# A change to a kernel

A Trainium2 kernel in raw Bass. Each change is traced through the code before it is run; then its result is given, and at the end why.

## The inputs

From the reference program:

~~~python
kernel_name = 'mk_perceiver_d2_seqx_r8_e46d29'
~~~

The reference program's inputs, by name, type and shape:

~~~text
x: float32 [64, 32, 128]
ctx_1024: float32 [64, 257, 128]
mask_Bx1x1xS2_fk0: float32 [64, 1, 1, 257]
mask_BxS2_bk0: bool [64, 257]
L0_xattn_Wq: float32 [128, 128]
L0_xattn_bq: float32 [128]
L0_xattn_Wk: float32 [128, 128]
L0_xattn_bk: float32 [128]
L0_xattn_Wv: float32 [128, 128]
L0_xattn_bv: float32 [128]
L0_xattn_Wo: float32 [128, 128]
L0_xattn_bo: float32 [128]
L0_attn_Wq: float32 [128, 128]
L0_attn_Wk: float32 [128, 64]
L0_attn_Wv: float32 [128, 64]
L0_attn_memory: float32 [64, 64]
L0_attn_memory_norm: float32 [64]
L0_attn_memory_weight: float32 [1]
L0_ffn_router_w: float32 [128, 8]
L0_ffn_router_b: float32 [8]
L0_ffn_w1: float32 [8, 128, 512]
L0_ffn_b1: float32 [8, 512]
L0_ffn_w2: float32 [8, 512, 128]
L0_ffn_b2: float32 [8, 128]
L1_xattn_Wq: float32 [128, 1024]
L1_xattn_Wkv: float32 [128, 2048]
L1_xattn_Wout: float32 [1024, 128]
L1_xattn_bout: float32 [128]
L1_xattn_g_media: float32 [128]
L1_xattn_b_media: float32 [128]
L1_xattn_g_latent: float32 [128]
L1_xattn_b_latent: float32 [128]
L1_attn_dw_w: float32 [128, 1, 4]
L1_attn_dw_b: float32 [128]
L1_attn_pw_w: float32 [128, 128]
L1_attn_pw_b: float32 [128]
L1_attn_ln1_g: float32 [128]
L1_attn_ln1_b: float32 [128]
L1_attn_f_w: float32 [384, 128]
L1_attn_f_b: float32 [384]
L1_attn_dp_w: float32 [128, 192]
L1_attn_ln2_g: float32 [128]
L1_attn_ln2_b: float32 [128]
L1_attn_mlp_w1: float32 [512, 128]
L1_attn_mlp_b1: float32 [512]
L1_attn_mlp_w2: float32 [128, 512]
L1_attn_mlp_b2: float32 [128]
L1_attn_ln3_g: float32 [128]
L1_attn_ln3_b: float32 [128]
L1_ffn_w_gate: float32 [512, 128]
L1_ffn_w_up: float32 [512, 128]
L1_ffn_w_down: float32 [128, 512]
~~~

## The kernel

This version passes the check below. Parts that the changes do not touch are left out, as marked.

~~~python
import concourse.bass as bass
from concourse import mybir
from contextlib import ExitStack
F32 = mybir.dt.float32
I32 = mybir.dt.int32
BF16 = mybir.dt.bfloat16
ALU = mybir.AluOpType
ACT = mybir.ActivationFunctionType
AXX = mybir.AxisListType.X
BATCH, LAT, D, CTX = 64, 32, 128, 257
TOK = BATCH * LAT
HEADS = 16
CHUNK = 512
NCH = TOK // CHUNK
TILES = TOK // 128
EPS = 1e-5
LOWEST = -3.3895313892515355e38
class Core:
    def __init__(self, nc, ctx):
        self.nc, self.ctx = nc, ctx
        self.bank = ctx.enter_context(nc.psum_tensor("bank", [128, 8, CHUNK], F32))
        self.xT = self.sb("xT", [128, TOK])
        self.yT = self.sb("yT", [128, TOK])
        self.ident = self.sb("ident", [128, 128])
# ... lines 25 to 31 left out
    def sb(self, name, shape, dt=F32, ctx=None):
        return (ctx or self.ctx).enter_context(self.nc.sbuf_tensor(name, shape, dt))
    def sem(self, name):
        return self.ctx.enter_context(self.nc.semaphore(name))
# ... lines 36 to 51 left out
        def sb(prefix, shapes, dt=F32):
            return {n: core.sb(f"{prefix}_{n}", shape, dt) for n, shape in shapes.items()}
# ... lines 54 to 121 left out
def layernorm(core, name, src, dst, gamma=None, beta=None, twice=False, room=None, fetch=None):
    nc = core.nc
    mean, var = core.bank[:, 0:4, :], core.bank[:, 4:8, :]
    with ExitStack() as own:
        sq, rstd = room or [core.sb(f"{name}_{n}", [128, TOK], ctx=own) for n in ("sq", "rstd")]
        mean_ready, centred, squared, var_ready, log_ready, rstd_ready, scaled = core.norm_sems
        before = core.norms * NCH
        core.norms += 1
        spent, spent_sems = core.spent, core.spent_sems
        core.spent, core.spent_sems = ExitStack(), []
# ... lines 132 to 161 left out
        def _(act):
            nc.scalar.preload_act_table_set("natural_log_exp_and_others")
            for s in range(NCH + 1):
# ... lines 165 to 167 left out
                if s >= 1:
                    act.wait_ge(var_ready, before + s)
                    nc.scalar.activation(chunk(rstd, s - 1), var[:, s - 1, :], ACT.Ln, bias=(core.eps_twice if twice else core.eps)[:, 0:1],
                                         scale=1.0 + EPS if twice else 1.0).then_inc(log_ready, 1)
                    act.wait_ge(log_ready, before + s)
                    nc.scalar.activation(chunk(rstd, s - 1), chunk(rstd, s - 1), ACT.Exp, scale=-0.5).then_inc(rstd_ready, 1)
def cross_attention_0(core, t):
    nc = core.nc
    DH, GROUPS, RING = D // HEADS, 4, 4
    QUADS = BATCH // RING
    layernorm(core, "ln0", core.xT, core.yT)
    with ExitStack() as own:
        sb = lambda n, s, dt=F32: core.sb(n, s, dt, own)
        sem = core.stage_sem
        w = core.weights
        wq, wk, wv, wo, bias, bv = (w.a[n] for n in ("wq", "wk", "wv", "wo", "bias", "bv"))
        qT, oT = sb("a_qT", [128, TOK]), sb("a_oT", [128, TOK])
        own_head = sb("a_own_head", [128, 4])
        vl, vlast = sb("a_vl", [BATCH, 128]), sb("a_vlast", [128, BATCH, GROUPS, DH])
        ctT, low = sb("a_ctT", [128, RING, CTX]), sb("a_low", [128, RING, CTX])
        kT, qb = sb("a_kT", [128, 2, CTX]), sb("a_qb", [128, 2, 4, LAT])
        v = sb("a_v", [128, 2, 2, 4, GROUPS, DH + 1])
        P, nmax = sb("a_p", [128, 2, GROUPS, CTX]), sb("a_nmax", [128, 2, GROUPS])
        pT = sb("a_pT", [128, 2, 2, GROUPS, 4, LAT])
        edge = sb("a_edge", [128, 2, GROUPS, DH + 1])
        osum, orecip = sb("a_osum", [128, GROUPS, DH + 1]), sb("a_orecip", [128, GROUPS])
        orow = sb("a_orow", [128, BATCH, GROUPS, DH])
        S = [core.bank[:, g, 0:CTX] for g in range(GROUPS)]
        TP = [core.bank[:, 4 + k, :] for k in range(2)]
        KP, VP = core.bank[:, 6, 0:CTX], core.bank[:, 7, 0:256]
        OP = core.bank[:, 7, 256:256 + GROUPS * (DH + 1)].rearrange("p (g d) -> p g d", g=GROUPS)
        q_made, q_copied, head_step, vl_made, vl_copied = (sem(f"a_{n}") for n in ("q_made", "q_copied", "head_step", "vl_made", "vl_copied"))
        vl_stored, vl_loaded, ones_made = sem("a_vl_stored"), sem("a_vl_loaded"), sem("a_ones_made")
        ct_loaded, low_loaded = ([sem(f"a_{n}_loaded{r}") for r in range(RING)] for n in ("ct", "low"))
        qb_made, k_made, k_copied, v_made, v_copied = (sem(f"a_{n}") for n in ("qb_made", "k_made", "k_copied", "v_made", "v_copied"))
        s_made, masked, exp_made, edge_made = (sem(f"a_{n}") for n in ("s_made", "masked", "exp_made", "edge_made"))
        t_made, t_copied, o_made, o_kept = (sem(f"a_{n}") for n in ("t_made", "t_copied", "o_made", "o_kept"))
        inverted, scaled, turned, out_made = (sem(f"a_{n}") for n in ("inverted", "scaled", "turned", "out_made"))
# ... lines 206 to 234 left out
        with nc.Block() as block:
# ... lines 236 to 267 left out
            def _(pool):
                def queries(i, r, first=False):
# ... lines 270 to 275 left out
                def edges(i, r, first):
# ... lines 277 to 280 left out
                    probs = P[:, r % 2, :, CTX - 1:CTX]
# ... lines 282 to 287 left out
                def body(i, first, last):
                    for r in range(RING):
                        edges(i, r, first)
                        if not (last and r >= 2):
                            queries(i, r + 2)
                peeled(pool, QUADS, body)
            @block.tensor
            def _(pe):
                def keys(i, r, first=False):
# ... lines 297 to 301 left out
                def values(i, r, first=False):
                    n = i * RING + r
                    if not first:
                        pe.wait_ge(o_kept, n - 1)
                    for k in range(2):
                        ins = nc.tensor.matmul(VP[:, 128 * k:128 * k + 128], ctT[:, r % RING, 128 * k:128 * k + 128], wv[:], start=True, stop=True)
                    ins.then_inc(v_made, 1)
                def scores(i, r, first=False):
                    n = i * RING + r
                    pe.wait_ge(k_copied, n + 1)
                    pe.wait_ge(qb_made, n + 1)
                    if not first:
                        pe.wait_ge(masked, n * GROUPS)
                    for g in range(GROUPS):
                        rows = slice(32 * g, 32 * g + 32)
                        nc.tensor.matmul(S[g], qb[rows, r % 2].rearrange("p h q -> p (h q)"), kT[rows, r % 2, :], start=True, stop=True).then_inc(s_made, 1)
                def transposes(i, r, first=False):
                    n = i * RING + r
                    pe.wait_ge(exp_made, (n + 1) * GROUPS)
                    if not first:
                        pe.wait_ge(t_copied, n * 2)
                    for k in range(2):
                        for g in range(GROUPS):
                            ins = nc.tensor.transpose(TP[k][:, 128 * g:128 * g + 128], P[:, r % 2, g, 128 * k:128 * k + 128], core.ident[:])
                        ins.then_inc(t_made, 1)
                def output(i, r, last=False):
                    n = i * RING + r
                    pe.wait_ge(t_copied, (n + 1) * 2)
                    pe.wait_ge(v_copied, n + (1 if last else 2))
                    if last:
                        pe.wait_ge(o_kept, n)
                    for g in range(GROUPS):
                        for k in range(2):
                            for h in range(4):
                                ins = nc.tensor.matmul(OP[32 * h:32 * h + 32, g, :], pT[:, r % 2, k, g, h, :], v[:, r % 2, k, h, g, :],
                                                       start=(k == 0), stop=(k == 1))
                    ins.then_inc(o_made, 1)
                def body(i, first, last):
                    for r in range(RING):
                        if not (last and r == RING - 1):
                            scores(i, r + 1)
                        if not (first and r == 0):
                            output(i, r - 1)
                        if not (last and r >= RING - 2):
                            keys(i, r + 2)
                        transposes(i, r, first and r == 0)
                        if not (last and r == RING - 1):
                            values(i, r + 1, first and r == 0)
# ... lines 350 to 356 left out
            def _(act):
                def exponential(i, r, g):
                    n = i * RING + r
                    act.wait_ge(masked, n * GROUPS + (g + 1))
                    nc.scalar.activation(P[:, r % 2, g, :], P[:, r % 2, g, :], ACT.Exp, bias=nmax[:, r % 2, g:g + 1], scale=-1.0).then_inc(exp_made, 1)
                def transposed(i, r, k, first):
                    n = i * RING + r
                    act.wait_ge(t_made, n * 2 + (k + 1))
                    if not (first and r < 2):
                        act.wait_ge(o_made, n - 1)
                    nc.scalar.activation(pT[:, r % 2, k].rearrange("p g h q -> p (g h q)"), TP[k], ACT.Copy).then_inc(t_copied, 1)
                def body(i, first, last):
                    for r in range(RING):
                        ahead = not (last and r == RING - 1)
                        if ahead:
                            for g in range(2):
                                exponential(i, r + 1, g)
                        for k in range(2):
                            transposed(i, r, k, first)
                        if ahead:
                            for g in range(2, GROUPS):
                                exponential(i, r + 1, g)
                for g in range(GROUPS):
                    exponential(0, 0, g)
                peeled(act, QUADS, body)
            @block.vector
            def _(dve):
                def mask(i, r, first=False):
                    n = i * RING + r
                    dve.wait_ge(low_loaded[r % RING], (i + r // RING) * 16 + 16)
                    if not first:
                        dve.wait_ge(t_made, (n - 1) * 2)
                        dve.wait_ge(edge_made, n - 1)
                    for g in range(GROUPS):
                        dve.wait_ge(s_made, n * GROUPS + (g + 1))
                        nc.vector.nop(nofuse=True)
                        nc.vector.tensor_tensor_reduce(P[:, r % 2, g, :], S[g], low[:, r % RING, :], -1.0, 3.4e38, ALU.add, ALU.min,
                                                       accum_out=nmax[:, r % 2, g:g + 1]).then_inc(masked, 1)
                def keys(i, r, first=False):
                    n = i * RING + r
                    dve.wait_ge(k_made, n + 1)
                    if not first:
                        dve.wait_ge(s_made, (n - 1) * GROUPS)
                    nc.vector.tensor_scalar(kT[:, r % 2, :], KP, bias[:, 1:2], None, ALU.add).then_inc(k_copied, 1)
                def values(i, r, first=False):
                    n = i * RING + r
                    dve.wait_ge(v_made, n + 1)
                    if not first:
                        dve.wait_ge(o_made, n - 1)
                    nc.vector.tensor_tensor(v[:, r % 2, :, :, :, 0:DH].rearrange("p k h g d -> p k (h g) d"), VP.rearrange("p (k h d) -> p k h d", k=2, d=DH),
                                            bv[:].rearrange("p (h d) -> p h d", d=DH).unsqueeze(1).broadcast_to([128, 2, HEADS, DH]), ALU.add).then_inc(v_copied, 1)
                def add_edge(i, r, last=False):
                    n = i * RING + r
                    if last:
                        dve.wait_ge(scaled, n)
                    dve.wait_ge(edge_made, n + 1)
                    dve.wait_ge(o_made, n + 1)
                    nc.vector.tensor_tensor(osum[:], OP, edge[:, r % 2], ALU.add).then_inc(o_kept, 1)
                def divide(i, r):
                    n = i * RING + r
                    dve.wait_ge(o_kept, n + 1)
                    nc.vector.reciprocal(orecip[:], osum[:, :, DH]).then_inc(inverted, 1)
                    dve.wait_ge(inverted, n + 1)
                    nc.vector.tensor_tensor(orow[:, bass.ds(n, 1)].rearrange("p a g d -> p (a g) d"), osum[:, :, 0:DH], orecip[:].unsqueeze(2).broadcast_to([128, GROUPS, DH]), ALU.mult).then_inc(scaled, 1)
                def body(i, first, last):
                    for r in range(RING):
                        if not (last and r == RING - 1):
# ... lines 424 to 426 left out
                        if not (last and r >= RING - 2):
                            keys(i, r + 2)
                        if not (first and r == 0):
                            divide(i, r - 1)
                        if not (last and r == RING - 1):
                            values(i, r + 1, first and r == 0)
                keys(0, 0, True)
                keys(0, 1, True)
                dve.wait_ge(ones_made, 1)
                values(0, 0, True)
                mask(0, 0, True)
                peeled(dve, QUADS, body)
                add_edge(QUADS, -1, True)
                divide(QUADS, -1)
        with nc.Block() as block:
            @block.vector
            def _(dve):
                for c in range(NCH):
                    nc.vector.transpose(chunk(oT, c), chunk(orow[:].rearrange("p b g d -> p (b g d)"), c)).then_inc(turned, 1)
                for c in range(NCH):
                    dve.wait_ge(out_made, c + 1)
                    nc.vector.scalar_tensor_tensor(chunk(core.xT, c), core.bank[:, c, :], bias[:, 3:4], chunk(core.xT, c),
                                                   ALU.add, ALU.add)
            @block.tensor
            def _(pe):
                for c in range(NCH):
                    pe.wait_ge(turned, c + 1)
                    nc.tensor.matmul(core.bank[:, c, :], wo[:], chunk(oT, c), start=True, stop=True).then_inc(out_made, 1)
def memory_attention_0(core, t):
    nc = core.nc
    DH, KV = 8, 64
    GROUPS = BATCH // 4
    layernorm(core, "ln1", core.xT, core.yT)
    with ExitStack() as own:
        sb = lambda n, s, dt=F32: core.sb(n, s, dt, own)
        sem = core.sem
        wq, wk, wv, mem, norm_col, gate = (core.weights.b[n] for n in ("wq", "wk", "wv", "mem", "norm_col", "gate"))
        w_loaded = core.weights.b_loaded
        norm = sb("b_norm", [128, 2])
# ... lines 466 to 472 stand in the diff
            @block.gpsimd
            def _(pool):
                step = 0
                def select(m, base, pattern, by):
                    nonlocal step
                    pool.wait_ge(mask_step, step)
                    nc.gpsimd.affine_select(out=m, in_=m, compare_op=ALU.is_ge, fill=0.0, base=base, pattern=pattern,
                                            channel_multiplier=by).then_inc(mask_step, 1)
# ... lines 481 to 487 stand in the diff
                                        pattern=[[-2, TILES], [-1, 2], [0, KV]], channel_multiplier=1).then_inc(mask_step, 1)
                step += 1
                for g in range(4):
# ... lines 491 to 498 stand in the diff
                for n, w in enumerate((wq, wk)):
                    for c in range(NCH):
                        nc.tensor.matmul(core.bank[:, n * NCH + c, :], w[:], chunk(core.yT, c), start=True, stop=True).then_inc(q_made, 1)
            @block.vector
            def _(dve):
                nc.vector.memset(norm[:], 0.0).then_inc(gate_step, 1)
                nc.vector.memset(gate[:, 1:2], 0.0).then_inc(gate_step, 1)
                dve.wait_ge(w_loaded, 128)
                dve.wait_ge(gate_step, 2)
                for r in range(2):
                    rows = slice(KV * r, KV * r + KV)
                    nc.vector.tensor_copy(norm[rows, r:r + 1], norm_col[rows, :])
                for n, dst in enumerate((qT, kT)):
                    for c in range(NCH):
                        dve.wait_ge(q_made, n * NCH + c + 1)
                        nc.vector.tensor_copy(chunk(dst, c), core.bank[:, n * NCH + c, :]).then_inc(q_copied, 1)
# ... lines 515 to 517 left out
                nc.vector.reciprocal(gate[:, 2:3], gate[:, 2:3]).then_inc(gate_step, 1)
                dve.wait_ge(gate_step, 5)
                nc.vector.tensor_scalar(gate[:, 3:4], gate[:, 2:3], -1.0, 1.0, ALU.mult, ALU.add)
            @block.scalar
            def _(act):
                act.wait_ge(w_loaded, 128)
                act.wait_ge(gate_step, 2)
                nc.scalar.activation(gate[:, 1:2], gate[:, 0:1], ACT.Exp, scale=-1.0).then_inc(gate_step, 1)
        with ExitStack() as loop:
            sb = lambda n, s, dt=F32: core.sb(n, s, dt, loop)
# ... lines 528 to 547 stand in the diff
            block = loop.enter_context(nc.Block())
            def due(n, delay):
                c, rest = divmod(n - delay, STEP)
                return c if rest == 0 and 0 <= c < NCH else None
            @block.gpsimd
            def _(pool):
                def body(i, first, last):
                    for j in range(2):
                        n = i * 2 + j
                        if not first:
                            pool.wait_ge(s_made, n - 1)
# ... lines 559 to 612 stand in the diff
                            ins = nc.tensor.matmul(DEN[:, 2 * m:2 * m + 2], high[:, 512 * c + 128 * m:512 * c + 128 * m + 128], norm[:], start=True, stop=True)
                        ins.then_inc(num_made, 1)
                    c = due(n, 3)
# ... lines 616 to 683 stand in the diff
                        act.wait_ge(elu_made, c + 1)
                        nc.scalar.activation(chunk(low, c), NUM, ACT.Copy).then_inc(num_kept, 1)
                    c = due(n, 4)
                    if c is not None:
                        act.wait_ge(turned, c + 1)
# ... lines 689 to 741 stand in the diff
                        nc.vector.tensor_scalar(chunk(low, c), chunk(qT, c), 0.0, None, ALU.min).then_inc(clipped, 1)
                    c = due(n, 1)
                    if c is not None:
                        dve.wait_ge(relu_made, c + 1)
                        dve.wait_ge(expd, c + 1)
                        nc.vector.scalar_tensor_tensor(chunk(high, c), chunk(low, c), -1.0, chunk(high, c), ALU.add, ALU.add).then_inc(elu_made, 1)
                    c = due(n, 3)
                    if c is not None:
                        dve.wait_ge(num_made, c + 1)
# ... lines 751 to 757 stand in the diff
                        nc.vector.tensor_tensor(chunk(low, c), chunk(low, c), SPREAD, ALU.mult).then_inc(weighed, 1)
# ... lines 759 to 785 stand in the diff
    def __init__(self, core, own):
        sb = lambda n, s, dt=F32: core.sb(n, s, dt, own)
        self.keyT = sb("x_keyT", [128, BATCH, CTX + LAT])
        self.affine = sb("x_affine", [128, 5])
        self.media, self.blank = sb("x_media", [128, 2, 128]), sb("x_blank", [128, 128])
        self.blank_made, self.blank_stored = core.sem("x_blank_made"), core.sem("x_blank_stored")
        self.wqk, self.wvo = sb("x_wqk", [128, HEADS, 128]), sb("x_wvo", [128, HEADS, 128])
        self.mask8, self.low = sb("x_mask8", [BATCH, CTX + LAT], mybir.dt.uint8), sb("x_low", [BATCH, CTX + LAT])
        self.low_dram = core.nc.dram_tensor("mask1_low", (BATCH, CTX + LAT), F32, kind="Internal").ap()
# ... lines 795 to 803 left out
def experts_0(core, t, cx):
    nc = core.nc
    E, HID, KCH, CHOICES = 8, 512, 4, 2
# ... lines 807 to 812 left out
    HEAD = 64
    BIG, BELOW_HALF = 1.5 * 2.0 ** 23, -255.0 / 512
    with ExitStack() as own:
        sb = lambda n, s, dt=F32: core.sb(n, s, dt, own)
# ... lines 817 to 833 left out
        taken = 44 * (CTX + LAT)
# ... lines 835 to 847 left out
        best, top, pick = (scratch(TILES) for _ in range(3))
        chosen, weighed = scratch(CHOICES * TILES, E), scratch(CHOICES * TILES, E)
        whole, parts128, ones, before = (scratch(128) for _ in range(4))
# ... lines 851 to 857 left out
        assert taken <= BATCH * (CTX + LAT)
        at_row = core.yT[:].bitcast(BF16).rearrange("p (n r) -> p n r", r=128)
        wide = lambda v: v.unsqueeze(2).broadcast_to([128, TILES, E])
# ... lines 861 to 872 left out
        def fetch(sp):
# ... lines 874 to 877 left out
            sp.dma_start(cx.media[:].rearrange("p n d -> p (n d)"), t["L1_xattn_media"].broadcast_to([128, 256])).then_inc(affine_loaded, 16)
# ... lines 879 to 881 left out
        sem = core.stage_sem
# ... lines 883 to 888 left out
        top_made, exp_made, gates_made, diagonals = (sem(f"c_{n}") for n in ("top_made", "exp_made", "gates_made", "diagonals"))
# ... lines 890 to 893 left out
        measured, summed, logged, rooted, centred, turned, kept = (
# ... lines 895 to 897 left out
        UP, Y, XT, TC = ([core.bank[:, 2 * n + r, :] for r in range(2)] for n in range(4))
# ... lines 899 to 975 left out
        def _(pe):
# ... lines 977 to 1045 left out
            for s in range(SLOTS + 1):
                if s % 4 == 0 and s < SLOTS:
                    _, values = nc.values_load_multi_w_load_instructions(weight_at[0:1, s:s + 4], engines=(mybir.EngineType.PE,), min_val=0, max_val=(E - 1) * WIDTH)
# ... lines 1049 to 1067 left out
        def _(act):
            def keep_product(n):
                dst, scale = ((cx.wqk, HEAD ** -0.5), (cx.wvo, 1.0))[n]
# ... lines 1071 to 1094 left out
            def keep_keys(u):
                act.wait_ge(turned, u + 1)
                if u == LAST:
                    keys, src = cx.keyT[:, :, CTX + LAT - 1], TC[u % 2][:, 0:BATCH]
                else:
                    keys = cx.keyT[:, 4 * (u // 2):4 * (u // 2) + 4, 128 * (u % 2):128 * (u % 2) + 128].rearrange("p b (r k) -> p b r k", r=4)
# ... lines 1101 to 1123 left out
        def _(dve):
# ... lines 1125 to 1151 left out
            def normalise(u):
                rows, tiles = rows_of(u)
                at = slot_of(u)
                dve.wait_ge(rooted, u + 1)
                for m in range(tiles):
                    ins = v.tensor_scalar(ct[0:rows, at, m, :], ct[0:rows, at, m, :], moments[0:rows, at, m, 0:1], rstd[0:rows, at, m:m + 1],
                                          ALU.subtract, ALU.mult)
                ins.then_inc(centred, 1)
# ... lines 1160 to 1223 left out
            def load_places(s):
                _, values = nc.values_load_multi_w_load_instructions(weight_at[0:1, s:s + 4], engines=(mybir.EngineType.DVE,), min_val=0, max_val=(E - 1) * WIDTH)
# ... lines 1226 to 1251 left out
def cross_attention_1(core, t, cx):
    nc = core.nc
    KEYS, BLOCKS = CTX + LAT, 10
    GROUPS = 4
# ... lines 1256 to 1259 left out
        sb = lambda n, s, dt=F32: core.sb(n, s, dt, own)
        sem = core.stage_sem
# ... lines 1262 to 1267 left out
        P, pT = sb("d_p", [128, 2, GROUPS, BLOCKS * 32]), sb("d_pT", [128, 2, GROUPS, BLOCKS * 32])
        nmax, total, rtotal = (sb(f"d_{n}", [128, 2, GROUPS]) for n in ("nmax", "total", "rtotal"))
        a, latent_part = sb("d_a", [128, 2, HEADS, 4, LAT]), sb("d_latent_part", [128, 4, 128])
        S = [core.bank[:, n, 0:KEYS] for n in (0, 1)]
# ... lines 1272 to 1275 left out
        lat_turned, lat_kept, lat_stored = (sem(f"d_lat_{n}") for n in ("turned", "kept", "stored"))
        padded, latents_placed = sem("d_padded"), sem("d_latents_placed")
        q_made, q_copied = sem("d_q_made"), sem("d_q_copied")
        s_made, max_made, exp_made, recip, normed, turned = (sem(f"d_{n}") for n in ("s_made", "max_made", "exp_made", "recip", "normed", "turned"))
        o_made, o_copied, out_made, out_added = (sem(f"d_{n}") for n in ("o_made", "o_copied", "out_made", "out_added"))
# ... lines 1281 to 1318 left out
                def normalise(i, u):
                    b, g = divmod(u, GROUPS)
                    pool.wait_ge(recip, i * UNITS + (u + 1))
                    p = P[:, b % 2, g, 0:KEYS]
                    nc.gpsimd.tensor_tensor(p, p, rtotal[:, b % 2, g:g + 1].broadcast_to([128, KEYS]), ALU.mult).then_inc(normed, 1)
                nc.gpsimd.tensor_copy(keyT[:, :, CTX - 1:EDGE], latT[:].rearrange("p (b q) -> p b q", b=BATCH)).then_inc(latents_placed, 1)
                nc.gpsimd.memset(P[:, :, :, KEYS:BLOCKS * 32], 0.0).then_inc(padded, 1)
                def body(i, first, last):
                    for u in range(UNITS):
                        normalise(i, u)
# ... lines 1329 to 1341 left out
                def scores(i, b, g, first):
                    u = b * GROUPS + g
                    if g == 0 and b % 4 == 0:
                        pe.wait_ge(q_copied, (i * 2 + b // 4) * 4 + 4)
                    if not (first and u < 2):
                        pe.wait_ge(max_made, i * UNITS + (u - 1))
                    nc.tensor.matmul(S[u % 2], q[:, b // 4, b % 4, 4 * g:4 * g + 4, :].rearrange("p h q -> p (h q)"),
                                     keyT[:, bass.ds(i * EIGHT + b, 1), :].rearrange("p a k -> p (a k)"), start=True, stop=True).then_inc(s_made, 1)
# ... lines 1350 to 1407 left out
                def exponential(i, u):
                    b, g = divmod(u, GROUPS)
                    act.wait_ge(max_made, i * UNITS + (u + 1))
                    p = P[:, b % 2, g, 0:KEYS]
                    nc.scalar.activation(p, p, ACT.Exp, bias=nmax[:, b % 2, g:g + 1], scale=-1.0,
                                         accum_out=total[:, b % 2, g:g + 1]).then_inc(exp_made, 1)
# ... lines 1414 to 1419 left out
                def body(i, first, last):
                    for b in range(EIGHT):
                        for g in range(GROUPS):
                            exponential(i, b * GROUPS + g)
                        if not (last and b >= 4):
                            queries(i, b)
                        if not (first and b == 0):
                            latent_means(i, b - 1)
# ... lines 1428 to 1443 left out
                def invert(i, u):
                    b, g = divmod(u, GROUPS)
                    dve.wait_ge(exp_made, i * UNITS + (u + 1))
                    nc.vector.reciprocal(rtotal[:, b % 2, g:g + 1], total[:, b % 2, g:g + 1]).then_inc(recip, 1)
# ... lines 1448 to 1501 left out
    core.spent, core.spent_sems = ExitStack(), []
    with ExitStack() as own:
        own.enter_context(spent)
        sb = lambda n, s, dt=F32: core.sb(n, s, dt, own)
        sem = core.sem
        cols, fb, pw, fw, dpa, dpb, w1, w2 = (core.weights.e[n] for n in ("cols", "fb", "pw", "fw", "dpa", "dpb", "w1", "w2"))
        fneg, fhalf, eps_twice = sb("e_fneg", [128, 4]), sb("e_fhalf", [128, 4]), sb("e_eps_twice", [128, 1])
        hT, taps, conv_bias = sb("e_hT", [128, TOK]), sb("e_taps", [128, K, 128]), sb("e_conv_bias", [128, 1])
        sq, rstd, both = sb("e_sq", [128, TOK]), sb("e_rstd", [128, TOK]), sb("e_both", [128, TOK])
        kept, new, cand, seq = (sb(f"e_{n}", [128, 2, 3, CHUNK]) for n in ("kept", "new", "cand", "seq"))
        mid = sb("e_mid", [128, 2, KCH, CHUNK])
        xT, yT = core.xT, core.yT
# ... lines 1514 to 1523 left out
        up_made, act_made, down_made, summed, finished = (sem(f"e_{n}") for n in ("up_made", "act_made", "down_made", "summed", "finished"))
# ... lines 1525 to 1833 left out
def quantised_ffn_1(core, t, z):
# ... lines 1835 to 1839 left out
    with ExitStack() as own:
        sb = lambda n, s, dt=F32: core.sb(n, s, dt, own)
        sem = core.sem
# ... lines 1843 to 1848 left out
        most, mult, sd = (sb(f"f_{n}", [128, TILES]) for n in ("most", "mult", "sd"))
        Y, X = [core.bank[:, n, :] for n in range(4)], [core.bank[:, n, :] for n in range(4, 8)]
# ... lines 1851 to 1854 left out
        gu_made, silu_made, h_made, most_made, pair_step, mult_made, rounded, clipped, t_made, t_copied, d_made, finished = (
            sem(f"f_{n}") for n in ("gu_made", "silu_made", "h_made", "most_made", "pair_step", "mult_made", "rounded", "clipped", "t_made", "t_copied", "d_made", "finished"))
# ... lines 1857 to 2021 left out
        core = Core(nc, ctx)
        core.weights = Weights(core)
# ... lines 2024 to 2069 left out
    cols = [a[f"L1_attn_{n}"] for n in ("ln1_g", "ln1_b", "ln2_g", "ln2_b", "ln3_g", "ln3_b", "pw_b", "mlp_b2", "dw_b")]
# ... lines 2071 to 2094 left out
~~~

## The check

Each version is built for the chip and then run in the instruction-level simulator with its race detector on. The run must end, and the outputs must be finite and agree with the reference within bounds. A version can fail by a data race, a semaphore race, a deadlock, NaN or inf, wrong values, a read of memory that it has not written, or a refusal by the build. The simulator fills memory that was never written with NaN and refuses most reads of bytes that still belong to an earlier tile.

## Change 1, to the kernel above

~~~diff
--- before.py
+++ after.py
@@ -466,7 +466,7 @@
         place = sb("b_place", [2 * TILES, TILES, 2, KV])
         qT, kT, aT = sb("b_qT", [128, TOK]), sb("b_kT", [128, TOK]), sb("b_aT", [128, TOK])
         own_head = sb("b_own_head", [128, 4])
-        key_scale = sb("b_key_scale", [128, 4])
+        query_scale = sb("b_query_scale", [128, 4])
         gate_step, mask_step = sem("b_gate_step"), sem("b_mask_step")
         q_made, q_copied = sem("b_q_made"), sem("b_q_copied")
         with nc.Block() as block:
@@ -481,7 +481,7 @@
                     step += 1
                 nc.gpsimd.memset(own_head[:], 1.0).then_inc(mask_step, 1)
                 nc.gpsimd.memset(place[:], 0.0).then_inc(mask_step, 1)
-                nc.gpsimd.memset(key_scale[:], DH ** -0.5).then_inc(mask_step, 1)
+                nc.gpsimd.memset(query_scale[:], DH ** -0.5).then_inc(mask_step, 1)
                 step = 3
                 pool.wait_ge(mask_step, step)
                 nc.gpsimd.affine_select(out=place[:], in_=place[:], compare_op=ALU.not_equal, fill=1.0, base=0,
@@ -491,8 +491,8 @@
                     rows = own_head[32 * g:32 * g + 32, :]
                     select(rows, 0, [[-DH, 4]], 1)
                     select(rows, DH - 1, [[DH, 4]], -1)
-                select(key_scale[:], 0, [[-32, 4]], 1)
-                select(key_scale[:], 31, [[32, 4]], -1)
+                select(query_scale[:], 0, [[-32, 4]], 1)
+                select(query_scale[:], 31, [[32, 4]], -1)
             @block.tensor
             def _(pe):
                 pe.wait_ge(w_loaded, 128)
@@ -528,20 +528,21 @@
             qb = sb("b_qb", [128, 2, 4, 4, LAT])
             kb = sb("b_kb", [128, 2, 4, 4, LAT])
             yg = sb("b_yg", [128, 2, 4, 4, LAT])
-            vb = sb("b_vb", [128, 2, 4, 128])
+            v = sb("b_v", [128, 2, 4, 4, DH + 1])
             p = sb("b_p", [128, 2, 4, 4, LAT])
             pT = sb("b_pT", [128, 2, 4, 128])
-            top, total, rtotal = (sb(f"b_{n}", [128, 2, 16]) for n in ("top", "total", "rtotal"))
-            odiag = sb("b_odiag", [128, 2, 4, 4, LAT])
-            S = [core.bank[:, n, :].rearrange("p (c k) -> p c k", k=LAT) for n in (0, 1)]
-            TP, OP, VP = (core.bank[:, n, :].rearrange("p (b k) -> p b k", b=4) for n in (2, 3, 4))
-            qb_made, yg_made, vb_cleared, v_made, v_copied, s_made = (sem(f"b_{n}") for n in ("qb_made", "yg_made", "vb_cleared", "v_made", "v_copied", "s_made"))
-            top_made, shifted, exp_made, summed, recip, normed = (sem(f"b_{n}") for n in ("top_made", "shifted", "exp_made", "summed", "recip", "normed"))
-            t_made, t_copied, o_made, o_masked, o_copied = (sem(f"b_{n}") for n in ("t_made", "t_copied", "o_made", "o_masked", "o_copied"))
+            top, rtotal = sb("b_top", [128, 2, 16]), sb("b_rtotal", [128, 16])
+            orow = sb("b_orow", [128, 16, DH])
+            S = core.bank[:, 0, :].rearrange("p (c k) -> p c k", k=LAT)
+            TP, VP = (core.bank[:, n, :].rearrange("p (b k) -> p b k", b=4) for n in (2, 4))
+            OP = core.bank[:, 1::2, 0:4 * (DH + 1)].rearrange("p h (b d) -> p b h d", b=4)
+            qb_made, yg_made, ones_made, v_made, v_copied, s_made = (sem(f"b_{n}") for n in ("qb_made", "yg_made", "ones_made", "v_made", "v_copied", "s_made"))
+            top_made, shifted, exp_made = (sem(f"b_{n}") for n in ("top_made", "shifted", "exp_made"))
+            t_made, t_copied, o_made, o_inverted, o_scaled, o_turned = (sem(f"b_{n}") for n in ("t_made", "t_copied", "o_made", "o_inverted", "o_scaled", "o_turned"))
             low, high = sb("b_low", [128, TOK]), sb("b_high", [128, TOK])
             inverse, inverse_t = sb("b_inverse", [128, 8]), sb("b_inverse_t", [8, 128])
-            NUM, SPREAD = core.bank[:, 5, :], core.bank[:, 7, :]
-            DEN, TURNED = core.bank[:, 6, 0:8], core.bank[0:8, 6, 128:256]
+            NUM, SPREAD = core.bank[:, 6, :], core.bank[:, 6, :]
+            DEN, TURNED = core.bank[:, 1, 256:264], core.bank[0:8, 3, 256:384]
             clipped, relu_made, expd, elu_made, num_made, num_kept, inverted, turned, turned_kept, spread, weighed, chain = (
                 sem(f"b_{n}") for n in ("clipped", "relu_made", "expd", "elu_made", "num_made", "num_kept", "inverted", "turned", "turned_kept", "spread", "weighed", "chain"))
             STEP = 3
@@ -559,54 +560,53 @@
                         toks = bass.ds(n * 128, 128)
                         queries, keys = (m[:, toks].rearrange("p (b q) -> p b q", b=4) for m in (qT, kT))
                         for g in range(4):
-                            nc.gpsimd.tensor_tensor(kb[:, j, :, g, :], keys, key_scale[:, g:g + 1].unsqueeze(2).broadcast_to([128, 4, LAT]), ALU.mult)
-                            ins = nc.gpsimd.tensor_tensor(qb[:, j, :, g, :], queries, own_head[:, g:g + 1].unsqueeze(2).broadcast_to([128, 4, LAT]), ALU.mult)
+                            nc.gpsimd.tensor_tensor(kb[:, j, :, g, :], keys, own_head[:, g:g + 1].unsqueeze(2).broadcast_to([128, 4, LAT]), ALU.mult)
+                            ins = nc.gpsimd.tensor_tensor(qb[:, j, :, g, :], queries, query_scale[:, g:g + 1].unsqueeze(2).broadcast_to([128, 4, LAT]), ALU.mult)
                         ins.then_inc(qb_made, 1)
-                nc.gpsimd.memset(vb[:], 0.0).then_inc(vb_cleared, 1)
+                nc.gpsimd.memset(v[:], 1.0).then_inc(ones_made, 1)
                 unrolled(GROUPS // 2, body)
             @block.tensor
             def _(pe):
-                def transposes(i, j, first=False):
-                    n = i * 2 + j
-                    pe.wait_ge(normed, n + 1)
-                    if not first:
+                def transposes(n):
+                    pe.wait_ge(exp_made, n + 1)
+                    if n >= 1:
                         pe.wait_ge(t_copied, n)
                     for b in range(4):
-                        ins = nc.tensor.transpose(TP[:, b, :], p[:, j % 2, b].rearrange("p c k -> p (c k)"), core.ident[:])
+                        ins = nc.tensor.transpose(TP[:, b, :], p[:, n % 2, b].rearrange("p c k -> p (c k)"), core.ident[:])
                     ins.then_inc(t_made, 1)
-                def scores(i, j, first):
-                    n = i * 2 + j
+                def scores(n):
+                    j = n % 2
                     pe.wait_ge(qb_made, n + 1)
-                    if not first:
-                        pe.wait_ge(shifted, n - 1)
+                    if n >= 1:
+                        pe.wait_ge(shifted, n)
                     for b in range(4):
-                        ins = nc.tensor.matmul(S[j].rearrange("p (b g) k -> p b (g k)", b=4)[:, b, :], qb[:, j, b].rearrange("p h q -> p (h q)"),
-                                               kb[:, j, b].rearrange("p g k -> p (g k)"), start=True, stop=True)
+                        ins = nc.tensor.matmul(S.rearrange("p (b h) k -> p b (h k)", b=4)[:, b, :], qb[:, j, b].rearrange("p g q -> p (g q)"),
+                                               kb[:, j, b].rearrange("p h k -> p (h k)"), start=True, stop=True)
                     ins.then_inc(s_made, 1)
-                def output(i, j, first=False):
-                    n = i * 2 + j
+                def output(n):
                     pe.wait_ge(t_copied, n + 1)
                     pe.wait_ge(v_copied, n + 1)
-                    if not first:
-                        pe.wait_ge(o_masked, n)
+                    if n >= 1:
+                        pe.wait_ge(o_scaled, n)
                     for b in range(4):
-                        ins = nc.tensor.matmul(OP[:, b, :], vb[:, j % 2, b, :], pT[:, j % 2, b, :], start=True, stop=True)
+                        for g in range(4):
+                            for h in range(4):
+                                rows, cols = slice(32 * h, 32 * h + 32), slice(32 * g, 32 * g + 32)
+                                ins = nc.tensor.matmul(OP[cols, b, h, :], pT[rows, n % 2, b, cols], v[rows, n % 2, b, g, :], start=True, stop=True)
                     ins.then_inc(o_made, 1)
-                def values(i, j, first):
-                    n = i * 2 + j
-                    if not (first and j == 0):
+                def values(n):
+                    if n >= 1:
                         pe.wait_ge(v_copied, n)
                     pe.wait_ge(yg_made, n + 1)
                     for b in range(4):
-                        ins = nc.tensor.matmul(VP[:, b, :], yg[:, j, b].rearrange("p r q -> p (r q)"), wv[:], start=True, stop=True)
+                        ins = nc.tensor.matmul(VP[:, b, :], yg[:, n % 2, b].rearrange("p r q -> p (r q)"), wv[:], start=True, stop=True)
                     ins.then_inc(v_made, 1)
-                    retrieve(n)
                 def retrieve(n):
                     c = due(n, 2)
                     if c is not None:
                         pe.wait_ge(elu_made, c + 1)
                         if c:
-                            pe.wait_ge(num_kept, c)
+                            pe.wait_ge(weighed, c)
                             pe.wait_ge(turned_kept, c)
                         nc.tensor.matmul(NUM, mem[:], chunk(high, c), start=True, stop=True)
                         for m in range(4):
@@ -616,68 +616,49 @@
                     if c is not None:
                         pe.wait_ge(inverted, c + 1)
                         nc.tensor.transpose(TURNED, inverse[:], core.ident[:]).then_inc(turned, 1)
-                    c = due(n, 5)
+                    c = due(n, 4)
                     if c is not None:
                         pe.wait_ge(turned_kept, c + 1)
-                        if c:
-                            pe.wait_ge(weighed, c)
+                        pe.wait_ge(num_kept, c + 1)
                         for m in range(4):
                             ins = nc.tensor.matmul(SPREAD[:, 128 * m:128 * m + 128], place[0:8, m].rearrange("r s d -> r (s d)"), inverse_t[:], start=True, stop=True)
                         ins.then_inc(spread, 1)
-                def body(i, first, last):
-                    for j in range(2):
-                        if not first:
-                            transposes(i, j - 2)
-                        scores(i, j, first)
-                        if not first:
-                            output(i, j - 2)
-                        values(i, j, first)
-                body(0, True, False)
-                transposes(1, -2, True)
-                scores(1, 0, False)
-                output(1, -2, True)
-                values(1, 0, False)
-                transposes(1, -1)
-                scores(1, 1, False)
-                output(1, -1)
-                values(1, 1, False)
-                for i in range(2, GROUPS // 2):
-                    body(i, False, False)
-                for j in (-2, -1):
-                    transposes(GROUPS // 2, j)
-                    output(GROUPS // 2, j)
+                for n in range(GROUPS):
+                    if n >= 1:
+                        transposes(n - 1)
+                    scores(n)
+                    if n >= 1:
+                        output(n - 1)
+                    values(n)
+                    retrieve(n)
+                transposes(GROUPS - 1)
+                output(GROUPS - 1)
             @block.scalar
             def _(act):
-                def transposed(i, j):
-                    act.wait_ge(t_made, i * 2 + j + 1)
-                    nc.scalar.activation(pT[:, j % 2], TP, ACT.Copy).then_inc(t_copied, 1)
-                def masked(i, j, first=False):
-                    act.wait_ge(o_made, i * 2 + j + 1)
-                    if not first:
-                        act.wait_ge(o_copied, i * 2 + j - 1)
+                def transposed(n):
+                    act.wait_ge(t_made, n + 1)
+                    nc.scalar.activation(pT[:, n % 2], TP, ACT.Copy).then_inc(t_copied, 1)
+                def exponential(n):
+                    act.wait_ge(shifted, n + 1)
+                    nc.scalar.activation(p[:, n % 2], p[:, n % 2], ACT.Exp).then_inc(exp_made, 1)
+                def values(n):
+                    act.wait_ge(v_made, n + 1)
                     for h in range(4):
-                        ins = nc.scalar.activation(odiag[:, j % 2, :, h, :], OP[:, :, 32 * h:32 * h + 32], ACT.Copy, scale=own_head[:, h:h + 1])
-                    ins.then_inc(o_masked, 1)
-                def exponential(i, j):
-                    act.wait_ge(shifted, i * 2 + j + 1)
-                    nc.scalar.activation(p[:, j], p[:, j], ACT.Exp).then_inc(exp_made, 1)
-                def values(i, j):
-                    act.wait_ge(v_made, i * 2 + j + 1)
-                    for g in range(4):
-                        rows = slice(32 * g, 32 * g + 32)
-                        ins = nc.scalar.activation(vb[rows, j, :, rows], VP[rows, :, rows], ACT.Copy)
+                        rows = slice(32 * h, 32 * h + 32)
+                        ins = nc.scalar.activation(v[rows, n % 2, :, :, 0:DH], VP[rows].rearrange("p b (g h d) -> p b g h d", g=4, h=4)[:, :, :, h, :], ACT.Copy)
                     ins.then_inc(v_copied, 1)
-                def tokens(i, j, first=False):
-                    if not first:
-                        act.wait_ge(v_made, i * 2 + j - 1)
-                    feats = core.yT[:, bass.ds((i * 2 + j) * 128, 128)].rearrange("p (b q) -> p b q", b=4)
-                    nc.scalar.activation(yg[:, j], feats.unsqueeze(2).broadcast_to([128, 4, 4, LAT]), ACT.Copy).then_inc(yg_made, 1)
-                def retrieve(n):
+                def tokens(n):
+                    if n >= 2:
+                        act.wait_ge(v_made, n - 1)
+                    feats = core.yT[:, 128 * n:128 * n + 128].rearrange("p (b q) -> p b q", b=4)
+                    nc.scalar.activation(yg[:, n % 2], feats.unsqueeze(2).broadcast_to([128, 4, 4, LAT]), ACT.Copy).then_inc(yg_made, 1)
+                def features(n):
                     c = due(n, 0)
                     if c is not None:
                         nc.scalar.activation(chunk(high, c), chunk(qT, c), ACT.Relu).then_inc(relu_made, 1)
                         act.wait_ge(clipped, c + 1)
                         nc.scalar.activation(chunk(low, c), chunk(low, c), ACT.Exp).then_inc(expd, 1)
+                def retrieve(n):
                     c = due(n, 3)
                     if c is not None:
                         act.wait_ge(num_made, c + 1)
@@ -689,53 +670,35 @@
                         if c:
                             act.wait_ge(spread, c)
                         nc.scalar.activation(inverse_t[:], TURNED, ACT.Copy).then_inc(turned_kept, 1)
-                act.wait_ge(vb_cleared, 1)
-                for j in range(2):
-                    tokens(0, j, True)
-                    exponential(0, j)
-                    values(0, j)
-                    retrieve(j)
-                for j in range(2):
-                    tokens(1, j)
-                    transposed(1, j - 2)
-                    exponential(1, j)
-                    masked(1, j - 2, True)
-                    values(1, j)
-                    retrieve(2 + j)
-                for i in range(2, GROUPS // 2):
-                    for j in range(2):
-                        tokens(i, j)
-                        transposed(i, j - 2)
-                        exponential(i, j)
-                        masked(i, j - 2)
-                        values(i, j)
-                        retrieve(i * 2 + j)
-                for j in (-2, -1):
-                    transposed(GROUPS // 2, j)
-                    masked(GROUPS // 2, j)
+                act.wait_ge(ones_made, 1)
+                for n in range(GROUPS + 1):
+                    if n >= 1:
+                        values(n - 1)
+                        transposed(n - 1)
+                    if n < GROUPS:
+                        retrieve(n)
+                        tokens(n)
+                        exponential(n)
+                        features(n)
             @block.vector
             def _(dve):
-                def shift(i, j):
-                    n = i * 2 + j
+                def shift(n):
+                    j = n % 2
                     dve.wait_ge(s_made, n + 1)
-                    nc.vector.tensor_reduce(top[:, j], S[j], AXX, ALU.max).then_inc(top_made, 1)
+                    nc.vector.tensor_reduce(top[:, j], S, AXX, ALU.max).then_inc(top_made, 1)
                     dve.wait_ge(top_made, n + 1)
-                    nc.vector.tensor_tensor(p[:, j].rearrange("p b c k -> p (b c) k"), S[j], top[:, j].unsqueeze(2).broadcast_to([128, 16, LAT]),
+                    nc.vector.tensor_tensor(p[:, j].rearrange("p b c k -> p (b c) k"), S, top[:, j].unsqueeze(2).broadcast_to([128, 16, LAT]),
                                             ALU.subtract).then_inc(shifted, 1)
-                def normalise(i, j):
-                    n, jj = i * 2 + j, j % 2
-                    probs = p[:, jj].rearrange("p b c k -> p (b c) k")
-                    dve.wait_ge(exp_made, n + 1)
-                    nc.vector.tensor_reduce(total[:, jj], probs, AXX, ALU.add).then_inc(summed, 1)
-                    dve.wait_ge(summed, n + 1)
-                    nc.vector.reciprocal(rtotal[:, jj], total[:, jj]).then_inc(recip, 1)
-                    dve.wait_ge(recip, n + 1)
-                    nc.vector.tensor_tensor(probs, probs, rtotal[:, jj].unsqueeze(2).broadcast_to([128, 16, LAT]), ALU.mult).then_inc(normed, 1)
-                def output(i, j):
-                    n = i * 2 + j
-                    dve.wait_ge(o_masked, n + 1)
-                    nc.vector.tensor_reduce(aT[:, bass.ds(n * 128, 128)].rearrange("p (b q) -> p b q", b=4),
-                                            odiag[:, j % 2].rearrange("p b h q -> p b q h"), AXX, ALU.add).then_inc(o_copied, 1)
+                def output(n):
+                    dve.wait_ge(o_made, n + 1)
+                    nc.vector.reciprocal(rtotal[:].rearrange("p (b h) -> p b h", b=4), OP[:, :, :, DH]).then_inc(o_inverted, 1)
+                    dve.wait_ge(o_inverted, n + 1)
+                    if n >= 1:
+                        dve.wait_ge(o_turned, n)
+                    nc.vector.tensor_tensor(orow[:].rearrange("p (b h) d -> p b h d", b=4), OP[:, :, :, 0:DH],
+                                            rtotal[:].rearrange("p (b h) -> p b h", b=4).unsqueeze(3).broadcast_to([128, 4, 4, DH]), ALU.mult).then_inc(o_scaled, 1)
+                    dve.wait_ge(o_scaled, n + 1)
+                    nc.vector.transpose(aT[:, 128 * n:128 * n + 128], orow[:].rearrange("p c d -> p (c d)")).then_inc(o_turned, 1)
                 def retrieve(n):
                     c = due(n, 0)
                     if c is not None:
@@ -751,7 +714,7 @@
                         if c:
                             dve.wait_ge(turned, c)
                         nc.vector.reciprocal(inverse[:], DEN).then_inc(inverted, 1)
-                    c = due(n, 6)
+                    c = due(n, 5)
                     if c is not None:
                         dve.wait_ge(num_kept, c + 1)
                         dve.wait_ge(spread, c + 1)
@@ -759,27 +722,17 @@
                         dve.wait_ge(weighed, c + 1)
                         nc.vector.scalar_tensor_tensor(chunk(core.xT, c), chunk(low, c), gate[:, 2:3], chunk(core.xT, c), ALU.mult, ALU.add).then_inc(chain, 1)
                 def attended(c):
-                    dve.wait_ge(o_copied, 4 * c + 4)
+                    dve.wait_ge(o_turned, 4 * c + 4)
                     dve.wait_ge(chain, c + 1)
                     nc.vector.scalar_tensor_tensor(chunk(core.xT, c), chunk(aT, c), gate[:, 3:4], chunk(core.xT, c), ALU.mult, ALU.add)
-                def body(i, outputs):
-                    for j in range(2):
-                        if not (isinstance(i, int) and i == j == 0):
-                            normalise(i, j - 1)
-                        shift(i, j)
-                        if j >= 2 - outputs:
-                            output(i, j - 3)
-                        retrieve(i * 2 + j)
-                        if (i * 2 + j) % 4 == 3 and i * 2 + j >= 7:
-                            attended((i * 2 + j - 7) // 4)
-                body(0, 0)
-                body(1, 1)
-                for i in range(2, GROUPS // 2):
-                    body(i, 2)
-                normalise(GROUPS // 2, -1)
-                output(GROUPS // 2, -3)
-                output(GROUPS // 2, -2)
-                output(GROUPS // 2, -1)
+                for n in range(GROUPS):
+                    shift(n)
+                    if n >= 1:
+                        output(n - 1)
+                    retrieve(n)
+                    if n % 4 == 3 and n >= 7:
+                        attended((n - 7) // 4)
+                output(GROUPS - 1)
                 attended(NCH - 1)
 class Context:
     RING = 6
~~~

### Trace

1. Hunks in order.
 - `key_scale` is renamed `query_scale`: same [128, 4] buffer, memset and two selects.
 - The loop buffers change. `v` [128,2,4,4,9] replaces `vb`; `orow` replaces `odiag`; `total` goes.
 - PSUM is remapped. S is bank 0, TP bank 2, VP bank 4. OP is banks 1, 3, 5, 7, columns 0:36. NUM and SPREAD are both bank 6. DEN is bank 1 columns 256:264. TURNED is bank 3 columns 256:384, partitions 0:8.
 - Pool: the masks swap between `kb` and `qb`; the memset of `v` increments `ones_made`.
 - PE: flat loop over n, 32x32 tiled output, new waits for NUM and SPREAD.
 - ACT: flat loop, no masking, four `v` copies.
 - DVE: normalisation moves behind the output, then a 32x32 transpose into `aT`; delay 6 becomes 5.

2. Is the algebra kept? `qb[:, j, :, g, :]` holds the 32 features of group g. `kb[:, j, :, g, :]` holds features 8h to 8h+7 of every group, with h in place of g. The score matmul gives partition (g q), columns (h k), for head 4g+h. After the transpose, `pT[rows, n % 2, b, cols]` has k on rows of h and q on columns of g. `v[rows, n % 2, b, g, :]` takes VP columns 32g+8h+d on rows of h. The product lands at `OP[cols, b, h, :]`. `orow` has column 32b+8h+d on partition 32g+q, and the block transpose puts feature 32g+8h+d against token 32b+q. The values agree with the intended layout.

3. Is the denominator written before it is read? `nc.gpsimd.memset(v[:], 1.0).then_inc(ones_made, 1)` fills column DH. ACT waits `ones_made` 1 and writes only `0:DH`. PE reads `v` behind `v_copied`. The sum over 32 keys in column 8 is therefore finite and non-zero.

4. Are the tiled matmuls legal? Rows start at 0/32/64/96, as do output partitions. Row tile h writes bank 2h+1, so different row tiles never share a bank; the Trainium skill's PSUM page warns that two row tiles in one bank collide. Each is nine columns with start and stop set, so no accumulation is open for another start to cut. DVE reads OP as its single PSUM tensor, with `rtotal` from SBUF.

5. Buffer turns.
 - S: `scores(n)` waits `shifted` n.
 - p: `shift(n)` waits `s_made` n+1, and PE issued `transposes(n-2)` in iteration n-1, before `scores(n)`.
 - pT: `transposed(n)` waits `t_made` n+1; that transpose is issued in iteration n+1, after `output(n-2)` in n-1.
 - v: `values(n)` on PE follows `output(n-2)`.
 - OP: `output(n)` waits `o_scaled` n.
 - `orow` waits `o_turned` n; `rtotal` is rewritten only after DVE waited the previous `o_scaled`.
 - yg: `act.wait_ge(v_made, n - 1)`.

6. Does it hang? n=0: scores, shift, tokens, exponential; features waits `clipped` 1 from DVE after shift(0). n=1: PE transposes(0) with `exp_made` 1, ACT values(0) and transposed(0), PE output(0), DVE output(0), elu for c=0. n=2: NUM/DEN wait `elu_made` 1. n=3: DVE inverts, PE turns. n=4: ACT keeps the turned block, PE spreads. n=5: DVE weighs c=0, then PE's `weighed` 1 allows NUM of c=1. The last chunk runs at n=11, 12, 13, 14, below 16. `attended` runs at 7, 11, 15 and after the loop, with `chain` already up. No cycle appears.

7. Bank 6: can NUM and SPREAD meet? SPREAD waits `num_kept` c+1, so ACT has read NUM. The next NUM waits `weighed` c, so DVE has read SPREAD. Both directions are closed.

8. Bank 1: does OP at h=0 meet DEN? The skill's PSUM page says accesses by different engines to one bank and quadrant collide even in disjoint columns. At n=2, PE issues `output(1)` (`o_made` 2), `values(2)`, then `retrieve(2)`. Its DEN write waits only `elu_made` 1, since c=0 skips the other two. DVE signals `elu_made` 1 in retrieve(1), before its output(1). DVE's output(1) then reads OP bank 1 in `reciprocal(...)` and the multiply, freed by `o_made` 2.
 Does another wait order them? `values(2)` waits `v_copied` 2 and `yg_made` 3. ACT's tokens(2) follows values(1), transposed(1) and retrieve(2), none of which waits `o_scaled`. The next `o_scaled` wait on PE is in `output(2)`, in iteration 3. So the write to bank 1 columns 256:264, all partitions, is unordered with DVE's read of columns 0:36. The same occurs at n=5, 8 and 11: for c≥1 `weighed` c comes from DVE retrieve(3c+2), which follows output(3c+1), so those three trips are in fact closed. Only c=0 is open here.

9. The reverse in bank 1: DVE reads DEN at n=3; PE's `retrieve(3)` waits `inverted` 1 before `output(3)` is issued in iteration 4. Closed.

10. Bank 3: TURNED against OP at h=1. The TURNED write at n=3 waits `inverted` 1, which follows DVE output(2), so the write is safe. ACT's read is `activation(inverse_t[:], TURNED, ...)` in iteration 4, directly after transposed(3). That transposed(3) raises `t_copied` to 4, which is what PE `output(3)` waits for, with `v_copied` 4 and `o_scaled` 3. PE's wait on `turned_kept` comes only in retrieve(4), after `output(3)`. So PE writes bank 3, partitions 0:32 included, while ACT may be reading bank 3, partitions 0:8. Nothing orders them, and it repeats at n=7, 10 and 13.

11. How the detector treats banks is not printed. The cross-attention code does place `pe.wait_ge(o_kept, n - 1)` before VP and `v_copied` n+2 before OP, which keeps those two apart in shared bank 7. These waits also serve ordinary reuse, so they support the point without proving it.

12. Weighing: algebra, reuse and progress hold. What remains is unordered pairs across engines in one bank and quadrant, among them DEN write against OP read in bank 1 at n=2, met first, then OP write against TURNED read in bank 3 from n=4. Their bytes are disjoint, so a detector working by bytes alone would let the version through. The forecast is a PSUM bank conflict reported as a data race.

Verdict before the run: it fails with a data race (chance of passing: 29 in 100).

### Result

The version failed with a data race.

~~~text
PsumBankConflict: PSUM bank conflict (core 0): DVE READ(bank) and the earlier PE WRITE(bank) both use PSUM bank 1, partitions 0-31, and nothing orders them: the earlier instruction is PE instruction #3206 and engine DVE is only synchronized with PE instructions through #3197.
Prior Instruction I-2506 :  PE Matmult out=[dt.float32@bank_set+774:[[4096, 128], [1, 2]]] in=[dt.float32@b_norm_set:[[2, 128], [1, 2]], dt.float32@b_high_set+384:[[2048, 128], [1, 128]]] start_tensor_calc=True stop_tensor_calc=True tile_size=(128, 128) tile_position=(0, 0)  update:S[b_num_made]++1
Current Instruction I-3978 : DVE Reciprocal wait:S[b_o_made]>=2 out=[dt.float32@b_rtotal_set:[[16, 128], [1, 16]]] in=[dt.float32@bank_set+520:[[4096, 128], [9, 4], [1024, 4]]]  update:S[b_o_inverted]++1
~~~

## Trying a fix

Step 8 found this. At n=2 the DEN matmul, whose end raises `b_num_made`, writes bank 1 unordered with the DVE reciprocal of `output(1)`, which waits `b_o_made` 2. PE must await `o_scaled` n. Step 10's open pair in bank 3 needs `turned_kept` before `output(n)`.

~~~diff
--- before.py
+++ after.py
@@ -589,4 +589,7 @@
                     if n >= 1:
                         pe.wait_ge(o_scaled, n)
+                    c = due(n, 3)
+                    if c is not None:
+                        pe.wait_ge(turned_kept, c + 1)
                     for b in range(4):
                         for g in range(4):
@@ -606,4 +609,5 @@
                     if c is not None:
                         pe.wait_ge(elu_made, c + 1)
+                        pe.wait_ge(o_scaled, n)
                         if c:
                             pe.wait_ge(weighed, c)
~~~

Before DEN, `o_scaled` n puts both DVE reads of `output(n-1)` first; DVE needs only work PE has already issued. Before `output(n)` at n=3, 6, 9, 12, `turned_kept` c+1 puts the read of TURNED first; ACT reaches it after `transposed(n)`, which needs only `transposes(n)`. Neither wait closes a cycle, and no space or count changes. The remaining risk is a fault the first message hid, in values or left-out code. Chance of passing: 88 in 100.

The patched version passed the check.

The run confirms that the two waits satisfy the check; the patched version was not run on a chip. Neither wait was run alone, so the bank 3 wait rests on the code. The patch cures both pairs and keeps the remap. From chunk 1 on, `weighed` c already implies `o_scaled` n. At n=2 the matmul into `NUM`, in bank 6, also waits, which neither pair requires; the wait could stand after that matmul, before those into `DEN`.

## Why change 1 failed

The rule is in the message and on the Trainium skill's PSUM page. That page measures a TensorE write against a VectorE read in one bank and quadrant as `PSUM_COLLISION` with wrong data, even at disjoint columns. On hardware the read could return wrong data whenever the two overlap.

Before the change separate banks protected these lines: `OP` had bank 3 to itself, while `DEN` and `TURNED` were in bank 6.

The trace in hindsight. The forecast was right, and step 8 decided it: it names the pair, the bank and the trip, and the message confirms all three. Within step 8, "The same occurs at n=5, 8 and 11" is false; as its own next clause says, `weighed` c orders those trips, so only chunk 0 at n=2 is open.

The doubt in step 11 is settled: between two different engines in PSUM the check works by bank and partitions, not by bytes. Step 10's second pair, `output(3)` against ACT's read of `TURNED`, follows from the code but was not run to a report. The patched version still shares bank 3 there, but is ordered by `pe.wait_ge(turned_kept, c + 1)` inside `output`.

To carry over. When a change moves a small PSUM result into spare columns of a bank that another product uses, order every two accesses by different engines that share the bank and a 32-partition quadrant, in whichever direction the code needs. Disjoint columns do not excuse a pair, and on the chip two reads by different engines count as well. Check the first trip separately, where `if c:` drops waits.
